# A change to a kernel

A Trainium2 kernel in Tile. Each change is traced through the code before it is run; then its result is given, and at the end why.

## The inputs

From the reference program:

~~~python
kernel_name = 'mk_hybrid_d1_jaxref_r4_43a904'
~~~

The reference program's inputs, by name, type and shape:

~~~text
L0_attn_a_x: float32 [2, 1024, 512]
L0_attn_a_W_qkv: float32 [1536, 512]
L0_attn_a_b_qkv: float32 [1536]
L0_attn_a_W_out: float32 [512, 512]
L0_attn_a_b_out: float32 [512]
L0_attn_b_w_qkv: float32 [512, 1536]
L0_attn_b_b_qkv: float32 [1536]
L0_attn_b_w_proj: float32 [512, 512]
L0_attn_b_b_proj: float32 [512]
L0_ffn_w_gate: float32 [2048, 512]
L0_ffn_w_up: float32 [2048, 512]
L0_ffn_w_down: float32 [512, 2048]
~~~

## The kernel

This version passes the check below. Parts that the changes do not touch are left out, as marked.

~~~python
from contextlib import ExitStack, nullcontext
import concourse.bass as bass
import concourse.tile as tile
from concourse import bass_isa, mybir
from concourse.masks import make_identity
from concourse._compat import with_exitstack
FP = mybir.dt.float32
HP = mybir.dt.float16
BF = mybir.dt.bfloat16
I32 = mybir.dt.int32
AF = mybir.ActivationFunctionType
ALU = mybir.AluOpType
AX = mybir.AxisListType
PSUM = bass.MemoryType.PSUM
DRAM = bass.MemoryType.DRAM
NB, S, C = 2, 1024, 512
HID = 2048
TB = 512
RS = 32.0 ** -0.5
NEG = -float(2.0 ** 100)
QKV_AT = [(-2.6, 0.5), (0.5, 2.2), (2.2, 5.0), (7.0, 11.5), (12.6, 16.2), (16.8, 20.2), (20.8, 24.2), (24.8, 28.2)]
S_AT, T_AT = (-1.4, -0.6), (0.1, 1.0)
RINGS = (7, 3)
LOAD_AT = -1.98
PREP2_AT = (5.0, 11.5)
SUM_J = 1
BUFS = {"xn": 2, "x1": 6, "v": 4, "p": 2, "phl": 2, "so": 3, "tmp": 2, "hl": 2, "ot": 5, "wa": 2, "gu": 3, "wd": 3, "th": 2, "gh": 4}
PREP_AT = (-1.0, 3.8)
FFN_AT = [(4, 0.0), (8, 0.9), (12, 1.55), (16, 2.9), (20, 3.55), (24, 4.9), (28, 5.55), (32, 6.9), (36, 8.01)]
QUEUES = {"split": "sync", "stage": "sync", "w1": "sync", "x": "sync", "wq": "sync", "qkst": "sync", "vst": "sync", "qkld": "sync", "vld": "sync", "mt": "sync", "wo": "sync", "wg": "sync", "wd": "sync", "out": "sync", "c": "sync"}
MANUAL = {mybir.EngineType.PE}
HI = "ap"
P_LN, P_EVAC, P_ATT, P_ATD, P_FIN = 100, 300, 200, 0, 100
XS = 1024.0
PSC = 16384.0
@with_exitstack
def tile_two_layers(ctx, tc, x, w1, bp1, bv1, bo1, w2, bp2, bv2, bo2, wgu, wd, out):
    nc = tc.nc
    pool = lambda name, bufs, **k: ctx.enter_context(tc.tile_pool(name=name, bufs=bufs, **k))
    cst = pool("cst", 1)
    lay = pool("lay", 1)
    ring = pool("ring", 1)
    st = pool("st", 2)
    xnp = pool("xn", BUFS["xn"])
    x1p = pool("x1", BUFS["x1"])
    xtp = pool("xt", 1)
    stp = pool("stg", 1)
    vp = pool("v", BUFS["v"])
    pp = pool("p", BUFS["p"])
    phl = pool("phl", BUFS["phl"])
    sop = pool("so", 1)
    tmp = pool("tmp", BUFS["tmp"])
    hlp = pool("hl", BUFS["hl"])
    otp = pool("ot", BUFS["ot"])
    wap = pool("wa", BUFS["wa"])
    gup = pool("gu", BUFS["gu"])
    wdp = pool("wd", BUFS["wd"])
    thp = pool("th", BUFS["th"])
    ghp = pool("gh", BUFS["gh"])
    drs = pool("drs", 1, space=DRAM)
# ... lines 61 to 65 left out
    QUEUE = {k: getattr(nc, v) for k, v in QUEUES.items()}
    ident = cst.tile([128, 128], FP, tag="ident", name="ident")
    make_identity(nc, ident)
    identh = cst.tile([128, 128], HP, tag="identh", name="identh")
    nc.gpsimd.tensor_copy(identh, ident)
    maskS = cst.tile([128, 640], BF, tag="maskS", name="maskS")
# ... lines 72 to 74 left out
    sel = cst.tile([8, 4, 32], HP, tag="sel", name="sel")
    nc.vector.tensor_tensor(sel, ident[0:8, 0:4].unsqueeze(2).to_broadcast([8, 4, 32]),
                            ident[0:8, 4:8].unsqueeze(2).to_broadcast([8, 4, 32]), ALU.add)
    psc = cst.tile([2, TB], HP, tag="psc", name="psc")
    nc.gpsimd.memset(psc, PSC)
    mhalf = cst.tile([128, 1], FP, tag="mhalf", name="mhalf")
    nc.gpsimd.memset(mhalf, -0.5)
    half = cst.tile([128, 1], FP, tag="half", name="half")
    nc.gpsimd.memset(half, 0.5)
    NK, NQ = RINGS
    kst = [ring.tile([128, 4, TB], HP, tag=f"k{i}", name=f"k{i}") for i in range(NK)]
    qst = [ring.tile([128, 4, TB], HP, tag=f"q{i}", name=f"q{i}") for i in range(NQ)]
    ws1 = drs.tile([8, 128, 2, 2, 512], HP, tag="ws1", name="ws1")
    ws2 = drs.tile([8, 128, 2, 2, 512], HP, tag="ws2", name="ws2")
    wsg = drs.tile([16, 128, 2, 2, 512], HP, tag="wsg", name="wsg")
    wsd = drs.tile([8, 128, 2, 2, 512], HP, tag="wsd", name="wsd")
    xmid = drs.tile([NB * S, C], FP, tag="xmid", name="xmid")
    def pow2(f, inv, a):
        n = a.shape[-1]
        t = st.tile([128, 4], FP, tag="p2", name="p2", bufs=2)
        nc.vector.tensor_scalar(t[:, :n], a, 1e-30, None, ALU.max)
        nc.vector.tensor_scalar(f.bitcast(I32), t[:, :n].bitcast(I32), 0x7F800000, None, ALU.bitwise_and)
        nc.vector.reciprocal(inv, f)
    def split_chunk(src, dst, sc, into=gup, tag="gu", hi="pp"):
        o = into.tile([128, 2, 2, 512], HP, tag=tag, name="wsplit")
        for sub in range(2):
            if hi[sub] == "a":
                nc.scalar.activation(o[:, sub, 0, :], src[:, sub, :], AF.Copy, scale=sc[sub])
            else:
                nc.gpsimd.tensor_scalar(o[:, sub, 0, :], src[:, sub, :], sc[sub], 0.0, ALU.mult, ALU.add)
            nc.vector.scalar_tensor_tensor(o[:, sub, 1, :], src[:, sub, :], sc[sub], o[:, sub, 0, :],
                                           ALU.mult, ALU.subtract)
        QUEUE["split"].dma_start(dst, o)
        return o
    def stage(src, c):
        t = wdp.tile([128, 2, 512], FP, tag="wd", name="wstage")
        QUEUE["stage"].dma_start(t, src[:, c * 1024:(c + 1) * 1024].rearrange("p (s n) -> p s n", s=2))
        return t
    def amax(dst, src):
        nc.vector.tensor_reduce(dst, src, AX.X, ALU.max, apply_absolute_value=True)
    def ssq(dst, src):
        j = tmp.tile([128, 512], FP, tag="t", name="sqj")
        for sub in range(2):
            nc.scalar.activation(j, src[:, sub, :], AF.Square, accum_out=dst[:, sub:sub + 1])
    def allmax(pk, n):
        ar = st.tile([128, 4], FP, tag="ar", name="ar")
        nc.gpsimd.partition_all_reduce(ar[:, 0:n], pk[:, 0:n], 128, bass_isa.ReduceOp.max)
        return ar
    def root(a):
        nc.gpsimd.tensor_tensor(a, a, half, ALU.pow)
    def attn_scales(am, bpt, L):
        pk = st.tile([128, 4], FP, tag="pk", name="pk")
        nc.vector.tensor_reduce(pk[:, 0:1], am[:, 0:12], AX.X, ALU.max)
        amax(pk[:, 1:2], bpt)
        ar = allmax(pk, 2)
        root(ar[:, 0:1])
        nc.vector.scalar_tensor_tensor(ar[:, 1:2], ar[:, 0:1], 512.0, ar[:, 1:2], ALU.mult, ALU.add)
        f = lay.tile([128, 2], FP, tag=f"f{L}", name=f"f{L}")
        inv = lay.tile([128, 2], FP, tag=f"inv{L}", name=f"inv{L}")
        pow2(f, inv, ar[:, 0:2])
        sc = lay.tile([128, 12], FP, tag=f"sc{L}", name=f"sc{L}")
# ... lines 136 to 145 left out
        bt = lay.tile([128, 8], FP, tag=f"bt{L}", name=f"bt{L}")
# ... lines 147 to 155 left out
    def out_scales(am, r, L):
        pk = st.tile([128, 4], FP, tag="pk", name="pko")
        nc.vector.tensor_reduce(pk[:, 0:1], am, AX.X, ALU.max)
        ar = allmax(pk, 1)
        root(ar[:, 0:1])
        f = lay.tile([128, 2], FP, tag=f"fo{L}", name=f"fo{L}")
        pow2(f[:, 0:1], f[:, 1:2], ar[:, 0:1])
        nc.vector.tensor_scalar(r["swo"], f[:, 1:2], 2.0 ** 13, None, ALU.mult)
        nc.vector.tensor_scalar(r["co"], r["fb"], f[:, 0:1], 2.0 ** -24, ALU.mult, ALU.mult)
    def load_bp(L):
        t = lay.tile([128, 12], FP, tag=f"bp{L}", name=f"bp{L}")
        nc.sync.dma_start(t, bp2 if L else bp1)
        return t
    def load_bv(L):
        r = rr[L]
        r["bv"] = lay.tile([128, 512], FP, tag="bv", name=f"bv{L}")
        nc.sync.dma_start(r["bv"], (bv2 if L else bv1).to_broadcast([128, 512]))
        nc.vector.tensor_scalar(r["bv"], r["bv"], r["s"], None, ALU.mult)
    def load_bo(L):
        rr[L]["bo"] = lay.tile([128, 512], FP, tag="bo", name=f"bo{L}")
        nc.sync.dma_start(rr[L]["bo"], (bo2 if L else bo1).to_broadcast([128, 512]))
    def view(t):
        return t.rearrange("p s n -> p (s n)").rearrange("p (s n) -> p s n", s=2)
    def load_attn1():
        bpt = load_bp(0)
        hold = []
        for c in range(8):
            if c < 4:
                t = vp.tile([128, 2, 512], FP, tag="v", name="w1v")
            else:
                t = pp.tile([128, 2, 512], FP, tag="pf", name="w1p") if c < 6 else \
                    wdp.tile([128, 2, 512], FP, tag="wd", name="w1d")
            QUEUE["w1"].dma_start(t, w1[:, c * 1024:(c + 1) * 1024].rearrange("p (s n) -> p s n", s=2))
            hold.append(t)
        return hold, bpt
    def scale_attn1(hold, bpt):
        am = lay.tile([128, 16], FP, tag="am", name="am1")
        for c in range(6):
            ssq(am[:, 2 * c:2 * c + 2], hold[c])
        r = attn_scales(am[:, 0:12], bpt, 0)
        for c in range(6, 8):
            ssq(am[:, 2 * c:2 * c + 2], hold[c])
        out_scales(am[:, 12:16], r, 0)
        r["ws"] = ws1
        return r
    def prep_attn2_units():
        u = []
        am = lay.tile([128, 16], FP, tag="am", name="am2")
        for c in range(8):
            u.append(lambda c=c: ssq(am[:, 2 * c:2 * c + 2], stage(w2, c)))
        def scales():
            r = attn_scales(am[:, 0:12], load_bp(1), 1)
            out_scales(am[:, 12:16], r, 1)
            r["ws"] = ws2
            rr[1] = r
        def split(c):
            k = rr[1]["swo"] if c >= 6 else rr[1]["sw"]
            split_chunk(stage(w2, c), ws2[c], (k, k))
        u.append(scales)
        for c in range(8):
            u.append(lambda c=c: split(c))
        return u
    def prep_ffn_units(rf):
        u = []
        for q in range(4):
            z = {}
            am = lay.tile([128, 2, 4], FP, tag=f"amf{q % 2}", name=f"amf{q}")
            amd = lay.tile([128, 4], FP, tag=f"amd{q % 2}", name=f"amd{q}")
            sc = lay.tile([128, 5], FP, tag=f"scf{q}", name=f"scf{q}")
            fd = lay.tile([128, 2], FP, tag=f"fd{q}", name=f"fd{q}")
            rf[q] = {"ct": sc[:, 3:4], "cd": sc[:, 4:5]}
            def load(q=q, z=z):
                t = stp.tile([128, 2, 2, 512], FP, tag="stg", name="wst2")
                z["t"] = [t[:, 0], t[:, 1]]
                for c in range(4):
                    src = wgu[:, (4 * q + c) * 1024:(4 * q + c + 1) * 1024].rearrange("p (s n) -> p s n", s=2)
                    if c < 2:
                        QUEUE["stage"].dma_start(z["t"][c], src)
                    else:
                        z["t"].append(stage(wgu, 4 * q + c))
            u.append(load)
            for c in range(4):
                u.append(lambda c=c, am=am, z=z: amax(am[:, :, c], z["t"][c]))
            def scales(am=am, sc=sc, q=q):
                pk = st.tile([128, 4], FP, tag="pk", name="pkf")
                nc.vector.tensor_reduce(pk[:, 0:2], am, AX.X, ALU.max)
                ar = allmax(pk, 2)
                f = lay.tile([128, 2], FP, tag=f"ff{q % 2}", name="ff")
                inv = lay.tile([128, 2], FP, tag=f"invf{q % 2}", name="invf")
                pow2(f, inv, ar[:, 0:2])
                nc.vector.tensor_scalar(sc[:, 0:2], inv, 2.0 ** 13, None, ALU.mult)
                nc.vector.tensor_scalar(sc[:, 3:4], f[:, 0:1], 2.0 ** -24, None, ALU.mult)
                nc.vector.tensor_scalar(sc[:, 4:5], f[:, 0:1], f[:, 1:2], 2.0 ** -8, ALU.mult, ALU.mult)
            u.append(scales)
            for c in range(4):
                u.append(lambda c=c, z=z, sc=sc, q=q: split_chunk(z["t"][c], wsg[4 * q + c], (sc[:, 0:1], sc[:, 1:2]),
                                                                  hi=HI))
            def down1(z=z, amd=amd, q=q):
                z["d"] = [stage(wd, 2 * q + c) for c in range(2)]
                for c in range(2):
                    ssq(amd[:, 2 * c:2 * c + 2], z["d"][c])
            def down2(z=z, amd=amd, sc=sc, fd=fd):
                pk = st.tile([128, 4], FP, tag="pk", name="pkd")
                nc.vector.tensor_reduce(pk[:, 0:1], amd, AX.X, ALU.max)
                ar = allmax(pk, 1)
                root(ar[:, 0:1])
                pow2(fd[:, 0:1], fd[:, 1:2], ar[:, 0:1])
                nc.vector.tensor_scalar(sc[:, 2:3], fd[:, 1:2], 2.0 ** 13, None, ALU.mult)
                nc.vector.tensor_scalar(sc[:, 4:5], sc[:, 4:5], fd[:, 0:1], None, ALU.mult)
            u += [down1, down2]
            for c in range(2):
                u.append(lambda c=c, z=z, sc=sc, q=q: split_chunk(z["d"][c], wsd[2 * q + c], (sc[:, 2:3], sc[:, 2:3]),
                                                                  hi=HI))
        return u
    def ahead(offset):
        return tc.high_priority(offset) if offset else nullcontext()
    def three(ps, lhs, rhs, n):
        m = 3 * n
        i = 0
        for k in range(n):
            if k:
                yield
            for a, b in ((0, 0), (0, 1), (1, 0)):
                nc.tensor.matmul(ps, lhsT=lhs(k, a), rhs=rhs(k, b), start=(i == 0), stop=(i == m - 1))
                i += 1
    def steps_of(w, n, f):
        it = []
        def step():
            if not it:
                it.append(f())
            next(it[0], None)
        return [(w / n, step)] * n
    def norm(src):
        with ahead(P_LN):
            s6 = st.tile([128, 6], FP, tag="s6", name="s6", bufs=3)
            nc.vector.bn_stats(s6, src)
            mv = st.tile([128, 2], FP, tag="mv", name="mv", bufs=3)
            nc.vector.bn_aggr(mv, s6)
            a = st.tile([128, 2], FP, tag="lna", name="lna", bufs=3)
            nc.vector.tensor_scalar(a[:, 0:1], mv[:, 0:1], -1.0, None, ALU.mult)
            nc.vector.tensor_scalar(a[:, 1:2], mv[:, 1:2], 1e-5, None, ALU.add)
            rs = st.tile([128, 1], FP, tag="lnr", name="lnr", bufs=3)
            nc.gpsimd.tensor_tensor(rs, a[:, 1:2], mhalf, ALU.pow)
            xn = xnp.tile([128, 512], FP, tag="xn", name="xn")
            nc.gpsimd.tensor_scalar(xn, src, a[:, 0:1], rs, ALU.add, ALU.mult)
        return xn
    def turn(xn, xT, tt):
        with ahead(P_LN):
            ps = psS.tile([128, 4, 128], FP, tag="s", name="psx")
            for k in range(4):
                nc.tensor.transpose(ps[:, k, :], xn[:, k * 128:(k + 1) * 128], ident)
            cols = slice(tt * 128, (tt + 1) * 128)
            nc.scalar.activation(xT[:, :, 0, cols], ps, AF.Copy, scale=XS)
            nc.vector.scalar_tensor_tensor(xT[:, :, 1, cols], ps, XS, xT[:, :, 0, cols], ALU.mult, ALU.subtract)
    steps = [(L, b, k) for L in range(2) for b in range(NB) for k in range(2)]
    K, Q, V, O, QD, VD = {}, {}, {}, {}, {}, {}
    def row0(n):
        L, b, k = steps[n]
        return b * S + k * TB
    def load_x(n, tt, into, tag):
        src = x if steps[n][0] == 0 else xmid
        xt = into.tile([128, 512], FP, tag=tag, name="xin")
        QUEUE["x"].dma_start(xt, src[row0(n) + tt * 128: row0(n) + (tt + 1) * 128, :])
        return xt
    def split(dst, t):
        nc.gpsimd.tensor_scalar(dst[:, 0, :], t, 1.0, 0.0, ALU.mult, ALU.add)
        nc.gpsimd.tensor_tensor(dst[:, 1, :], t, dst[:, 0, :], ALU.subtract)
    def qkv(n, given=None):
        u = []
        z = {}
        def ln(tt):
            z["xn", tt] = norm(given["x"][tt] if given else load_x(n, tt, xnp, "xin"))
        def lnt(tt):
            if tt == 0:
                z["xT"] = xtp.tile([128, 4, 2, TB], HP, tag="xtq", name=f"xtq{n}")
            turn(z["xn", tt], z["xT"], tt)
        def weights(c):
            if given:
                return given["w"](c)
            t = wap.tile([128, 2, 2, 512], HP, tag="wa", name="wqkv")
            QUEUE["wq"].dma_start(t, rr[steps[n][0]]["ws"][c])
            return t
        def qk(g, which):
            r = rr[steps[n][0]]
            if which == 0:
                z["w", g] = weights(g)
            xT, w = z["xT"], z["w", g]
            ps = psD.tile([128, 512], FP, tag="d", name="psqk")
            yield from three(ps, lambda k, a: w[:, which, a, k * 128:(k + 1) * 128],
                  lambda k, a: xT[:, k, a, :], 4)
            t = tmp.tile([128, 512], FP, tag="t", name="qkt")
            with ahead(P_EVAC):
                nc.scalar.activation(t, ps, AF.Identity, scale=r["cq" if which == 0 else "ck"],
                                     bias=r["bias"][:, 2 * g + which:2 * g + which + 1])
            hl = hlp.tile([128, 2, 512], HP, tag="hl", name="hl")
            split(hl, t)
            d = drr.tile([4, 2, 32, 512], HP, tag="qd", name="qd")
            QUEUE["qkst"].dma_start(d[:, 0, :, :], hl[:, 0, :])
            QUEUE["qkst"].dma_start(d[:, 1, :, :], hl[:, 1, :])
            QD[n, g, which] = d
        def v(tt):
            r = rr[steps[n][0]]
            if tt == 0:
                if steps[n][1:] == (0, 0):
                    load_bv(steps[n][0])
                z["wv"] = [weights(4), weights(5)]
                VD[n] = drr.tile([128, 4, 2, 512], HP, tag="vd", name="vd", bufs=4)
            xT, wv = z["xT"], z["wv"]
            ps = psD.tile([128, 512], FP, tag="d", name="psv")
            yield from three(ps, lambda k, a: xT[:, k, a, tt * 128:(tt + 1) * 128],
                  lambda k, a: wv[k // 2][:, k % 2, a, :], 4)
            t = tmp.tile([128, 512], FP, tag="t", name="vt")
            with ahead(P_EVAC):
                nc.vector.scalar_tensor_tensor(t, ps, r["ck"], r["bv"], ALU.mult, ALU.add)
            hl = hlp.tile([128, 2, 512], HP, tag="hl", name="hlv")
            split(hl, t)
            QUEUE["vst"].dma_start(VD[n][:, tt], hl)
        a = [(0.25, lambda tt=tt: ln(tt)) for tt in range(4)]
        b = [(0.25, lambda tt=tt: lnt(tt)) for tt in range(4)]
        u += [a[0], a[1], b[0], a[2], b[1], a[3], b[2], b[3]]
        for g in range(4):
            for w in range(2):
                u += steps_of(1, 4, lambda g=g, w=w: qk(g, w))
            if g == 1:
                for tt in range(4):
                    u += steps_of(1, 4, lambda tt=tt: v(tt))
        return u
    def load_qk(n, g):
        for which in range(2):
            d = QD.pop((n, g, which))
            both = d.rearrange("h r d n -> (r d) h n")
            hi = d[:, 0, :, :].rearrange("h d n -> d h n")
            if which == 0:
                q = qst[(4 * n + g) % NQ]
                Q[n, g] = q
                QUEUE["qkld"].dma_start(q[0:64, :, :], both)
                QUEUE["qkld"].dma_start(q[64:96, :, :], hi)
            else:
                kk = kst[(4 * n + g) % NK]
                K[n, g] = kk
                QUEUE["qkld"].dma_start(kk[0:32, :, :], hi)
                QUEUE["qkld"].dma_start(kk[32:96, :, :], both)
    def load_v(n, i):
        if i == 0:
            V[n] = []
        t = vp.tile([128, 4, 2, 256], HP, tag="v", name=f"v{n}_{i}")
        QUEUE["vld"].dma_start(t, VD[n][:, :, :, i * 256:(i + 1) * 256])
        V[n].append(t)
    ST = {}
    def s_unit(n, g, i, p):
        L, b, blk = steps[n]
        r, nk = rr[L], blk + 1
        if (n, g) not in ST:
            ST[n, g] = [st.tile([128, 4, 4, 2], FP, tag="bst", name="bst"),
                        st.tile([128, 4, 4, 2], FP, tag="sst", name="sst")]
        bst, sst = ST[n, g]
        q = Q[n, g]
        kk = K[n - nk + 1 + p, g]
        diag = p == nk - 1
        w = (i + 1) * 128 if diag else 512
        msk = maskS[:, 640 - w:640] if diag else maskS[:, 0:512]
        for h in range(4):
            if h:
                yield
            ps = psS.tile([128, 512], FP, tag="s", name="pss")
            with ahead(P_ATT):
                nc.tensor.matmul(ps[:, :w], lhsT=q[0:96, h, i * 128:(i + 1) * 128],
                                 rhs=kk[0:96, h, 0:w], start=True, stop=True)
            so = sop.tile([128, 512], FP, tag="so", name="so", bufs=BUFS["so"])
            bb = bst[:, i, h, p:p + 1]
            with ahead(P_ATD):
                nc.vector.tensor_tensor_reduce(out=so[:, :w], in0=ps[:, :w], in1=msk, op0=ALU.add,
                                               op1=ALU.min, scale=r["nal"], scalar=3.0e38, accum_out=bb)
                nc.scalar.activation(so[:, :w], so[:, :w], AF.Exp, scale=-1.0, bias=bb,
                                     accum_out=sst[:, i, h, p:p + 1])
    def s_fin(n, g):
        L, b, blk = steps[n]
        r, nk = rr[L], blk + 1
        bst, sst = ST[n, g]
        q = Q[n, g]
        m = st.tile([128, 4, 2, 4], HP, tag="mr", name="mr")
        m1, m2 = m[:, :, 0, :], m[:, :, 1, :]
        with ahead(P_FIN):
            if nk == 2:
                bm = st.tile([128, 4, 4], FP, tag="bm", name="bm")
                nc.vector.tensor_tensor(bm, bst[:, :, :, 0], bst[:, :, :, 1], ALU.min)
            else:
                bm = bst[:, :, :, 0]
            nc.vector.tensor_scalar(m1, bm, r["cm"], None, ALU.mult)
            nc.vector.scalar_tensor_tensor(m2, bm, r["cm"], m1, ALU.mult, ALU.subtract)
        yield
        with ahead(P_FIN):
            mt = rows(m, "mt")
            for t in range(2):
                QUEUE["mt"].dma_start(q[96 + t:97 + t, :, :], mt[4 * t:4 * t + 4, :])
        ST[n, g] = (bst, sst, m1, m2)
    def rows(m, tag):
        pm = psT.tile([8, 4, 128], HP, tag="s", name="pm")
        for i in range(4):
            nc.tensor.transpose(pm[:, i, :], m[:, i].rearrange("p t h -> p (t h)"), identh)
        mt = st.tile([8, TB], HP, tag=tag, name="mt", bufs=2 if tag == "mt" else 1)
        nc.scalar.copy(mt, pm.rearrange("p a b -> p (a b)"))
        return mt
    def s_sum(n, g):
# ... lines 460 to 462 left out
        bh = st.tile([128, 4, 4], FP, tag="bh", name="bh")
        nc.vector.tensor_tensor(bh, m1, m2, ALU.add)
        dl = st.tile([128, nk, 4, 4], FP, tag=f"dl{nk}", name="dl")
# ... lines 466 to 468 left out
        sm = st.tile([128, 4, 4], FP, tag="sm", name="sm")
# ... lines 470 to 474 left out
        ri = st.tile([128, 4, 2, 4], HP, tag="ri", name="ri")
# ... lines 476 to 480 left out
        prb = psT.tile([128, 512], FP, tag="s", name="prb")
        nc.tensor.matmul(prb, lhsT=sel.rearrange("p a b -> p (a b)"), rhs=rt, start=True, stop=True)
        rb = tmp.tile([128, 512], FP, tag="rb", name="rb", bufs=1)
        nc.scalar.activation(rb, prb, AF.Copy, scale=2.0 ** -28)
        ST[n, g] = rb
    PA, PH, LAST = {}, {}, {}
    def geo(n, j):
        dj = j - 4 * steps[n][2]
        q0 = dj * 128 if dj > 0 else 0
        return dj, q0, 512 - q0
    def t_unit(n, g, j):
# ... lines 492 to 496 left out
        hl = phl.tile([128, 2, 4, 512], HP, tag="phl", name="phl")
        PH[n, g, j] = hl
        for hp in range(2):
            pf = pp.tile([128, 2, 512], FP, tag="pf", name="pf")
            for h2 in range(2):
# ... lines 502 to 504 left out
                pt = psT.tile([128, 512], FP, tag="s", name="pst")
# ... lines 506 to 517 left out
    def av_unit(n, g, j):
        blk = steps[n][2]
        nj = 4 * (blk + 1)
        if j == 0:
            PA[n, g] = psA.tile([128, 512], FP, tag="a", name="pa")
        pa = PA[n, g]
        dj, q0, w = geo(n, j)
        hl = PH.pop((n, g, j))
# ... lines 526 to 535 left out
    def av_end(n, g):
        of = tmp.tile([128, 512], FP, tag="t", name="of")
        nc.vector.tensor_tensor(of, PA.pop((n, g)), ST.pop((n, g)), ALU.mult)
        o = otp.tile([128, 2, 512], HP, tag="o", name=f"o{n}_{g}")
        nc.gpsimd.tensor_scalar(o[:, 0, :], of, 1.0, 0.0, ALU.mult, ALU.add)
        LAST[n] = nc.gpsimd.tensor_tensor(o[:, 1, :], of, o[:, 0, :], ALU.subtract)
        O[n, g] = o
    def s_stream(k):
        n, g = k // 4, k % 4
        nk = steps[n][2] + 1
        u = []
        for i in range(4):
            for p in range(nk):
                u += steps_of(4, 4, lambda i=i, p=p: s_unit(n, g, i, p))
        return u + steps_of(2, 2, lambda: s_fin(n, g))
    def t_stream(k):
        n, g = k // 4, k % 4
        nj = 4 * (steps[n][2] + 1)
        u = []
        extra = steps_of(1, 3, lambda: s_sum(n, g))
        for j in range(nj + 1):
            t = steps_of(4, 4, lambda j=j: t_unit(n, g, j)) if j < nj else []
            v = steps_of(2, 3, lambda j=j: av_unit(n, g, j - 1)) if j else []
            u += t + v
            if extra and j >= SUM_J:
                u += [extra.pop(0)] if j < nj - 1 else extra
                if j >= nj - 1:
                    extra = []
        u.append((0.1, lambda: av_end(n, g)))
        return u
    def ffn(n, rf):
        L, b, k = steps[n]
        src = x if L == 0 else xmid
        dst = out if L == 1 else xmid
        z = {"x1": [], "wo": [], "gh": [], "wd": []}
        u = []
        def proj(tt):
# ... lines 573 to 575 left out
            if tt == 0:
                z["xT"] = xtp.tile([128, 4, 2, TB], HP, tag="xtf", name=f"xtf{n}")
                for i in range(2):
                    t = gup.tile([128, 2, 2, 512], HP, tag="gu", name="wo")
                    QUEUE["wo"].dma_start(t, r["ws"][6 + i])
                    z["wo"].append(t)
            wo = z["wo"]
            xr = x1p.tile([128, 512], FP, tag="x1", name="x1")
            QUEUE["x"].dma_start(xr, src[row0(n) + tt * 128: row0(n) + (tt + 1) * 128, :])
            with tc.issue_after(LAST[n].ins):
                nc.gpsimd.tensor_tensor(xr, xr, r["bo"], ALU.add)
            ps = psD.tile([128, 512], FP, tag="d", name="pso")
            yield from three(ps, lambda k, a: O[n, k][:, a, tt * 128:(tt + 1) * 128],
                  lambda k, a: wo[k // 2][:, k % 2, a, :], 4)
            with ahead(P_EVAC):
                nc.vector.scalar_tensor_tensor(xr, ps, r["co"], xr, ALU.mult, ALU.add)
            z["x1"].append(xr)
            z["xn", tt] = norm(xr)
        def gate_up(qt, c):
            xT = z["xT"]
            w = gup.tile([128, 2, 2, 512], HP, tag="gu", name="wgut")
            QUEUE["wg"].dma_start(w, wsg[4 * qt + c])
            pg = psD.tile([128, 512], FP, tag="d", name="pg")
            yield from three(pg, lambda k, a: w[:, 0, a, k * 128:(k + 1) * 128], lambda k, a: xT[:, k, a, :], 4)
            th = thp.tile([128, 512], FP, tag="th", name="th")
            with ahead(P_EVAC):
                nc.scalar.activation(th, pg, AF.Tanh, scale=rf[qt]["ct"])
                nc.vector.scalar_tensor_tensor(th, th, 1.0, pg, ALU.add, ALU.mult)
            yield
            pu = psD.tile([128, 512], FP, tag="d", name="pu")
            yield from three(pu, lambda k, a: w[:, 1, a, k * 128:(k + 1) * 128], lambda k, a: xT[:, k, a, :], 4)
            with ahead(P_EVAC):
                nc.vector.scalar_tensor_tensor(th, th, 2.0 ** -52, pu, ALU.mult, ALU.mult)
            hl = ghp.tile([128, 2, 512], HP, tag="gh", name="gh")
            nc.gpsimd.tensor_scalar(hl[:, 0, :], th, 1.0, 0.0, ALU.mult, ALU.add)
            nc.vector.tensor_tensor(hl[:, 1, :], th, hl[:, 0, :], ALU.subtract)
            z["gh"].append(hl)
        def down(qt, tt):
            if tt == 0:
                z["wds"] = []
                for i in range(2):
                    t = wdp.tile([128, 2, 2, 512], HP, tag="wd", name="wdt")
                    QUEUE["wd"].dma_start(t, wsd[2 * qt + i])
                    z["wds"].append(t)
            gh, wds, x1 = z["gh"][4 * qt:4 * qt + 4], z["wds"], z["x1"][tt]
            ps = psD.tile([128, 512], FP, tag="d", name="psd")
            yield from three(ps, lambda k, a: gh[k][:, a, tt * 128:(tt + 1) * 128],
                  lambda k, a: wds[k // 2][:, k % 2, a, :], 4)
            with ahead(P_EVAC):
                nc.vector.scalar_tensor_tensor(x1, ps, rf[qt]["cd"], x1, ALU.mult, ALU.add)
            if qt == 3:
                QUEUE["out"].dma_start(dst[row0(n) + tt * 128: row0(n) + (tt + 1) * 128, :], x1)
        for tt in range(4):
            u.append(steps_of(1, 4, lambda tt=tt: proj(tt)))
        for tt in range(4):
            u.append([(0.25, lambda tt=tt: turn(z["xn", tt], z["xT"], tt))])
        for qt in range(4):
            for c in range(4):
                u.append(steps_of(2, 8, lambda qt=qt, c=c: gate_up(qt, c)))
            for tt in range(4):
                u.append(steps_of(1, 4, lambda qt=qt, tt=tt: down(qt, tt)))
        return u
    xs0 = [load_x(0, tt, x1p, "x1") for tt in range(4)]
    hold, bpt1 = load_attn1()
    for kk in kst:
        QUEUE["c"].dma_start(kk[96:98, :, :], psc.unsqueeze(1).to_broadcast([2, 4, TB]))
    rr = [None, None]
    N = len(steps)
    NS = 4 * N
    rf = {}
    def split1(c):
        k = rr[0]["swo"] if c >= 6 else rr[0]["sw"]
        return split_chunk(hold[c], ws1[c], (k, k), wap, "wa", hi="aa")
    line = []
    def put(lo, hi, u, rank):
        tot = sum(w for w, _ in u)
        a = 0
        for w, f in u:
            line.append((lo + (hi - lo) * (a + 0.5 * w) / tot, rank, len(line), f))
            a += w
    def one(u):
        return [(1, f) for f in u]
    def scale1():
        rr[0] = scale_attn1(hold, bpt1)
    for n in range(N):
        u = qkv(n, {"x": xs0, "w": split1} if n == 0 else None)
        lo, hi = QKV_AT[n]
        if n == 0:
            put(-3.0, -2.9, u[:8], 0)
            put(-2.8, -2.7, one([scale1]), 0)
            u = u[8:]
        put(lo, hi, u, 2)
        ends = [t for t, _, _, _ in line[-len(u):]][-48:][3::4]
        for g in range(4):
            done = ends[2 * g + 1 if g < 2 else 2 * g + 5]
            t = max(4 * n + g + LOAD_AT, done + 0.01)
            put(t, t, one([lambda n=n, g=g: load_qk(n, g)]), 3)
        for i in range(2):
            t = max(4 * n - 0.9 + i, ends[7] + 0.01)
            put(t, t, one([lambda n=n, i=i: load_v(n, i)]), 3)
    for k in range(NS):
        n, g = k // 4, k % 4
        put(k + S_AT[0], k + S_AT[1], s_stream(k), 0)
        put(k + T_AT[0], k + T_AT[1], t_stream(k), 1)
    put(-0.3, -0.1, one([lambda: split1(6), lambda: split1(7)]), 2)
    put(*PREP_AT, one(prep_ffn_units(rf)), 4)
    put(*PREP2_AT, one(prep_attn2_units()), 4)
    fq = []
    for n in range(N):
        u = ffn(n, rf)
        p, t, rest = u[0:4], u[4:8], u[8:]
        d = [fq.pop() for _ in range(4)][::-1] if n else []
        head = p[0:2] + [t[0], p[2], t[1], p[3], t[2], t[3]]
        if d:
            head = [p[0], d[0], p[1], d[1], t[0], p[2], d[2], t[1], p[3], d[3], t[2], t[3]]
        fq += head + rest
    fq = [e for u in fq for e in u]
    ftot = sum(w for w, _ in fq) / N
    done = 0.0
    for w, f in fq:
        i = 0
        while done / ftot >= FFN_AT[i + 1][1]:
            i += 1
        (t0, f0), (t1, f1) = FFN_AT[i:i + 2]
        t = t0 + (t1 - t0) * (done / ftot - f0) / (f1 - f0)
        put(t + 0.01, t + 0.01, [(1, f)], 2)
        done += w
    with tc.manual_schedule(engines=MANUAL) if MANUAL else nullcontext():
        for _, _, _, f in sorted(line, key=lambda t: t[:3]):
            f()
_INS = ["x", "w1", "bp1", "bv1", "bo1", "w2", "bp2", "bv2", "bo2", "wgu", "wd"]
def _attn_layout(wt, b, wo):
    import numpy as np
    t = wt.reshape(4, 128, 3, 4, 128)
    qk = t[:, :, 0:2].transpose(1, 3, 2, 0, 4).reshape(128, 4096)
    v = t[:, :, 2].transpose(1, 0, 2, 3).reshape(128, 2048)
    o = wo.reshape(4, 128, 512).transpose(1, 0, 2).reshape(128, 2048)
    w = np.ascontiguousarray(np.concatenate([qk, v, o], axis=1))
    b3 = b.reshape(3, 4, 128)
    bp = np.concatenate([b3[0:2].transpose(2, 1, 0).reshape(128, 8), b3[2].transpose(1, 0)], axis=1)
    return w, np.ascontiguousarray(bp), np.ascontiguousarray(b[1024:].reshape(1, 512))
def kernel(**inputs):
    import numpy as np
# ... lines 719 to 723 left out
    gu = np.stack([a["L0_ffn_w_gate"], a["L0_ffn_w_up"]]).reshape(2, 16, 128, 4, 128)
    wgu = np.ascontiguousarray(gu.transpose(4, 1, 0, 3, 2).reshape(128, 16 * 1024))
    wd = np.ascontiguousarray(a["L0_ffn_w_down"].T.reshape(16, 128, 512).transpose(1, 0, 2).reshape(128, 8192))
# ... lines 727 to 735 left out
    args = [nc.dram_tensor(n, arrays[n].shape, mybir.dt.from_np(arrays[n].dtype), kind="ExternalInput").ap()
            for n in _INS]
    o = nc.dram_tensor("out", (NB * S, C), FP, kind="ExternalOutput").ap()
# ... lines 739 to 743 left out
~~~

## The check

Each version is built for the chip and then run in the instruction-level simulator with its race detector on. The run must end, and the outputs must be finite and agree with the reference within bounds. A version can fail by a data race, a semaphore race, a deadlock, NaN or inf, wrong values, a read of memory that it has not written, or a refusal by the build. The simulator fills memory that was never written with NaN and refuses most reads of bytes that still belong to an earlier tile. Tile gives a tile its slot at its first write; tiles of one tag take their slots in the order in which the code first writes them, while other ready work may be reordered; a deadlock over slots is found when the kernel is built.

## Change 1, to the kernel above

~~~diff
--- before.py
+++ after.py
@@ -18,14 +18,16 @@
 TB = 512
 RS = 32.0 ** -0.5
 NEG = -float(2.0 ** 100)
-QKV_AT = [(-2.6, 0.5), (0.5, 2.2), (2.2, 5.0), (7.0, 11.5), (12.6, 16.2), (16.8, 20.2), (20.8, 24.2), (24.8, 28.2)]
+QKV_AT = [(-2.5, 1.3), (2, 2), (2.2, 5.0), (7.0, 11.5), (12.6, 16.2), (16.8, 20.2), (20.8, 24.2), (24.8, 28.2)]
 S_AT, T_AT = (-1.4, -0.6), (0.1, 1.0)
 RINGS = (7, 3)
 LOAD_AT = -1.98
-PREP2_AT = (5.0, 11.5)
+PREP2_AT = (8.2, 13.5)
 SUM_J = 1
-BUFS = {"xn": 2, "x1": 6, "v": 4, "p": 2, "phl": 2, "so": 3, "tmp": 2, "hl": 2, "ot": 5, "wa": 2, "gu": 3, "wd": 3, "th": 2, "gh": 4}
-PREP_AT = (-1.0, 3.8)
+FIN_D, LN_W = 0.08, 0.4
+HEAD = "p0 d0 p1 d1 p2 t0 d2 p3 t1 d3 t2 t3"
+BUFS = {"xq": 2, "xf": 2, "x1": 6, "v": 4, "p": 2, "phl": 2, "so": 3, "tmp": 2, "hl": 2, "ot": 5, "wa": 2, "gu": 3, "wd": 3, "th": 2, "gh": 4}
+PREP_AT = (0.0, 3.0)
 FFN_AT = [(4, 0.0), (8, 0.9), (12, 1.55), (16, 2.9), (20, 3.55), (24, 4.9), (28, 5.55), (32, 6.9), (36, 8.01)]
 QUEUES = {"split": "sync", "stage": "sync", "w1": "sync", "x": "sync", "wq": "sync", "qkst": "sync", "vst": "sync", "qkld": "sync", "vld": "sync", "mt": "sync", "wo": "sync", "wg": "sync", "wd": "sync", "out": "sync", "c": "sync"}
 MANUAL = {mybir.EngineType.PE}
@@ -41,7 +43,8 @@
     lay = pool("lay", 1)
     ring = pool("ring", 1)
     st = pool("st", 2)
-    xnp = pool("xn", BUFS["xn"])
+    xqp = pool("xq", BUFS["xq"])
+    xfp = pool("xf", BUFS["xf"])
     x1p = pool("x1", BUFS["x1"])
     xtp = pool("xt", 1)
     stp = pool("stg", 1)
@@ -215,58 +218,56 @@
         for c in range(8):
             u.append(lambda c=c: split(c))
         return u
-    def prep_ffn_units(rf):
-        u = []
-        for q in range(4):
-            z = {}
-            am = lay.tile([128, 2, 4], FP, tag=f"amf{q % 2}", name=f"amf{q}")
-            amd = lay.tile([128, 4], FP, tag=f"amd{q % 2}", name=f"amd{q}")
-            sc = lay.tile([128, 5], FP, tag=f"scf{q}", name=f"scf{q}")
-            fd = lay.tile([128, 2], FP, tag=f"fd{q}", name=f"fd{q}")
-            rf[q] = {"ct": sc[:, 3:4], "cd": sc[:, 4:5]}
-            def load(q=q, z=z):
-                t = stp.tile([128, 2, 2, 512], FP, tag="stg", name="wst2")
-                z["t"] = [t[:, 0], t[:, 1]]
-                for c in range(4):
-                    src = wgu[:, (4 * q + c) * 1024:(4 * q + c + 1) * 1024].rearrange("p (s n) -> p s n", s=2)
-                    if c < 2:
-                        QUEUE["stage"].dma_start(z["t"][c], src)
-                    else:
-                        z["t"].append(stage(wgu, 4 * q + c))
-            u.append(load)
-            for c in range(4):
-                u.append(lambda c=c, am=am, z=z: amax(am[:, :, c], z["t"][c]))
-            def scales(am=am, sc=sc, q=q):
-                pk = st.tile([128, 4], FP, tag="pk", name="pkf")
-                nc.vector.tensor_reduce(pk[:, 0:2], am, AX.X, ALU.max)
-                ar = allmax(pk, 2)
-                f = lay.tile([128, 2], FP, tag=f"ff{q % 2}", name="ff")
-                inv = lay.tile([128, 2], FP, tag=f"invf{q % 2}", name="invf")
-                pow2(f, inv, ar[:, 0:2])
-                nc.vector.tensor_scalar(sc[:, 0:2], inv, 2.0 ** 13, None, ALU.mult)
-                nc.vector.tensor_scalar(sc[:, 3:4], f[:, 0:1], 2.0 ** -24, None, ALU.mult)
-                nc.vector.tensor_scalar(sc[:, 4:5], f[:, 0:1], f[:, 1:2], 2.0 ** -8, ALU.mult, ALU.mult)
-            u.append(scales)
-            for c in range(4):
-                u.append(lambda c=c, z=z, sc=sc, q=q: split_chunk(z["t"][c], wsg[4 * q + c], (sc[:, 0:1], sc[:, 1:2]),
-                                                                  hi=HI))
-            def down1(z=z, amd=amd, q=q):
-                z["d"] = [stage(wd, 2 * q + c) for c in range(2)]
-                for c in range(2):
-                    ssq(amd[:, 2 * c:2 * c + 2], z["d"][c])
-            def down2(z=z, amd=amd, sc=sc, fd=fd):
-                pk = st.tile([128, 4], FP, tag="pk", name="pkd")
-                nc.vector.tensor_reduce(pk[:, 0:1], amd, AX.X, ALU.max)
-                ar = allmax(pk, 1)
-                root(ar[:, 0:1])
-                pow2(fd[:, 0:1], fd[:, 1:2], ar[:, 0:1])
-                nc.vector.tensor_scalar(sc[:, 2:3], fd[:, 1:2], 2.0 ** 13, None, ALU.mult)
-                nc.vector.tensor_scalar(sc[:, 4:5], sc[:, 4:5], fd[:, 0:1], None, ALU.mult)
-            u += [down1, down2]
-            for c in range(2):
-                u.append(lambda c=c, z=z, sc=sc, q=q: split_chunk(z["d"][c], wsd[2 * q + c], (sc[:, 2:3], sc[:, 2:3]),
-                                                                  hi=HI))
-        return u
+    class Prep:
+        def __init__(self, q):
+            self.q = q
+            self.am = lay.tile([128, 2, 4], FP, tag=f"amf{q % 2}", name=f"amf{q}")
+            self.amd = lay.tile([128, 4], FP, tag=f"amd{q % 2}", name=f"amd{q}")
+            self.sc = lay.tile([128, 5], FP, tag=f"scf{q}", name=f"scf{q}")
+            self.fd = lay.tile([128, 2], FP, tag=f"fd{q}", name=f"fd{q}")
+            self.t, self.d, self.w = [], [], []
+            rf[q] = {"ct": self.sc[:, 3:4], "cd": self.sc[:, 4:5]}
+        def load(self, c):
+            if c < 2:
+                if c == 0:
+                    self.st = stp.tile([128, 2, 2, 512], FP, tag="stg", name="wst2")
+                self.t.append(self.st[:, c])
+                src = wgu[:, (4 * self.q + c) * 1024:(4 * self.q + c + 1) * 1024]
+                QUEUE["stage"].dma_start(self.t[c], src.rearrange("p (s n) -> p s n", s=2))
+            else:
+                self.t.append(stage(wgu, 4 * self.q + c))
+        def loadd(self, i):
+            self.d.append(stage(wd, 2 * self.q + i))
+        def amax(self, c):
+            amax(self.am[:, :, c], self.t[c])
+        def scales(self):
+            q, sc = self.q, self.sc
+            pk = st.tile([128, 4], FP, tag="pk", name="pkf")
+            nc.vector.tensor_reduce(pk[:, 0:2], self.am, AX.X, ALU.max)
+            ar = allmax(pk, 2)
+            f = lay.tile([128, 2], FP, tag=f"ff{q % 2}", name="ff")
+            inv = lay.tile([128, 2], FP, tag=f"invf{q % 2}", name="invf")
+            pow2(f, inv, ar[:, 0:2])
+            nc.vector.tensor_scalar(sc[:, 0:2], inv, 2.0 ** 13, None, ALU.mult)
+            nc.vector.tensor_scalar(sc[:, 3:4], f[:, 0:1], 2.0 ** -24, None, ALU.mult)
+            nc.vector.tensor_scalar(sc[:, 4:5], f[:, 0:1], f[:, 1:2], 2.0 ** -8, ALU.mult, ALU.mult)
+        def split(self, c):
+            sc = self.sc
+            self.w.append(split_chunk(self.t[c], wsg[4 * self.q + c], (sc[:, 0:1], sc[:, 1:2]), hi=HI))
+        def sum(self, i):
+            ssq(self.amd[:, 2 * i:2 * i + 2], self.d[i])
+        def scaled(self):
+            sc, fd = self.sc, self.fd
+            pk = st.tile([128, 4], FP, tag="pk", name="pkd")
+            nc.vector.tensor_reduce(pk[:, 0:1], self.amd, AX.X, ALU.max)
+            ar = allmax(pk, 1)
+            root(ar[:, 0:1])
+            pow2(fd[:, 0:1], fd[:, 1:2], ar[:, 0:1])
+            nc.vector.tensor_scalar(sc[:, 2:3], fd[:, 1:2], 2.0 ** 13, None, ALU.mult)
+            nc.vector.tensor_scalar(sc[:, 4:5], sc[:, 4:5], fd[:, 0:1], None, ALU.mult)
+        def splitd(self, i):
+            k = self.sc[:, 2:3]
+            self.w.append(split_chunk(self.d[i], wsd[2 * self.q + i], (k, k), hi=HI))
     def ahead(offset):
         return tc.high_priority(offset) if offset else nullcontext()
     def three(ps, lhs, rhs, n):
@@ -285,7 +286,7 @@
                 it.append(f())
             next(it[0], None)
         return [(w / n, step)] * n
-    def norm(src):
+    def norm(src, xn):
         with ahead(P_LN):
             s6 = st.tile([128, 6], FP, tag="s6", name="s6", bufs=3)
             nc.vector.bn_stats(s6, src)
@@ -296,7 +297,6 @@
             nc.vector.tensor_scalar(a[:, 1:2], mv[:, 1:2], 1e-5, None, ALU.add)
             rs = st.tile([128, 1], FP, tag="lnr", name="lnr", bufs=3)
             nc.gpsimd.tensor_tensor(rs, a[:, 1:2], mhalf, ALU.pow)
-            xn = xnp.tile([128, 512], FP, tag="xn", name="xn")
             nc.gpsimd.tensor_scalar(xn, src, a[:, 0:1], rs, ALU.add, ALU.mult)
         return xn
     def turn(xn, xT, tt):
@@ -320,18 +320,21 @@
     def split(dst, t):
         nc.gpsimd.tensor_scalar(dst[:, 0, :], t, 1.0, 0.0, ALU.mult, ALU.add)
         nc.gpsimd.tensor_tensor(dst[:, 1, :], t, dst[:, 0, :], ALU.subtract)
+    WQ = {}
     def qkv(n, given=None):
-        u = []
         z = {}
         def ln(tt):
-            z["xn", tt] = norm(given["x"][tt] if given else load_x(n, tt, xnp, "xin"))
+            xt = given["x"][tt] if n == 0 else load_x(n, tt, xqp, "xq")
+            z["xn", tt] = norm(xt, xt)
         def lnt(tt):
             if tt == 0:
-                z["xT"] = xtp.tile([128, 4, 2, TB], HP, tag="xtq", name=f"xtq{n}")
+                z["xT"] = xtp.tile([128, 4, 2, TB], HP, tag="xtf" if n == 1 else "xtq", name=f"xtq{n}")
             turn(z["xn", tt], z["xT"], tt)
         def weights(c):
-            if given:
-                return given["w"](c)
+            if n < 2:
+                if n == 0:
+                    WQ[c] = given["w"](c)
+                return WQ[c]
             t = wap.tile([128, 2, 2, 512], HP, tag="wa", name="wqkv")
             QUEUE["wq"].dma_start(t, rr[steps[n][0]]["ws"][c])
             return t
@@ -372,14 +375,9 @@
             QUEUE["vst"].dma_start(VD[n][:, tt], hl)
         a = [(0.25, lambda tt=tt: ln(tt)) for tt in range(4)]
         b = [(0.25, lambda tt=tt: lnt(tt)) for tt in range(4)]
-        u += [a[0], a[1], b[0], a[2], b[1], a[3], b[2], b[3]]
-        for g in range(4):
-            for w in range(2):
-                u += steps_of(1, 4, lambda g=g, w=w: qk(g, w))
-            if g == 1:
-                for tt in range(4):
-                    u += steps_of(1, 4, lambda tt=tt: v(tt))
-        return u
+        qks = [[steps_of(1, 4, lambda g=g, w=w: qk(g, w)) for w in range(2)] for g in range(4)]
+        vs = [steps_of(1, 4, lambda tt=tt: v(tt)) for tt in range(4)]
+        return [a[0], a[1], b[0], a[2], b[1], a[3], b[2], b[3]], qks, vs
     def load_qk(n, g):
         for which in range(2):
             d = QD.pop((n, g, which))
@@ -547,7 +545,7 @@
         for i in range(4):
             for p in range(nk):
                 u += steps_of(4, 4, lambda i=i, p=p: s_unit(n, g, i, p))
-        return u + steps_of(2, 2, lambda: s_fin(n, g))
+        return u
     def t_stream(k):
         n, g = k // 4, k % 4
         nj = 4 * (steps[n][2] + 1)
@@ -590,11 +588,14 @@
             with ahead(P_EVAC):
                 nc.vector.scalar_tensor_tensor(xr, ps, r["co"], xr, ALU.mult, ALU.add)
             z["x1"].append(xr)
-            z["xn", tt] = norm(xr)
+            z["xn", tt] = norm(xr, xfp.tile([128, 512], FP, tag="xf", name="xn"))
         def gate_up(qt, c):
             xT = z["xT"]
-            w = gup.tile([128, 2, 2, 512], HP, tag="gu", name="wgut")
-            QUEUE["wg"].dma_start(w, wsg[4 * qt + c])
+            if n == 0:
+                w = prep[qt].w[c]
+            else:
+                w = gup.tile([128, 2, 2, 512], HP, tag="gu", name="wgut")
+                QUEUE["wg"].dma_start(w, wsg[4 * qt + c])
             pg = psD.tile([128, 512], FP, tag="d", name="pg")
             yield from three(pg, lambda k, a: w[:, 0, a, k * 128:(k + 1) * 128], lambda k, a: xT[:, k, a, :], 4)
             th = thp.tile([128, 512], FP, tag="th", name="th")
@@ -612,8 +613,8 @@
             z["gh"].append(hl)
         def down(qt, tt):
             if tt == 0:
-                z["wds"] = []
-                for i in range(2):
+                z["wds"] = prep[qt].w[4:6] if n == 0 else []
+                for i in range(2 if n else 0):
                     t = wdp.tile([128, 2, 2, 512], HP, tag="wd", name="wdt")
                     QUEUE["wd"].dma_start(t, wsd[2 * qt + i])
                     z["wds"].append(t)
@@ -630,10 +631,23 @@
         for tt in range(4):
             u.append([(0.25, lambda tt=tt: turn(z["xn", tt], z["xT"], tt))])
         for qt in range(4):
+            pre = [[] for _ in range(5)]
+            if n == 0:
+                p = prep[qt]
+                pre[0] = ([lambda p=p: p.split(0)] if qt == 0 else []) + [lambda p=p: p.split(1), lambda p=p: p.split(2)]
+                pre[1] = [lambda p=p: p.split(3), lambda p=p: p.loadd(1), lambda p=p: p.sum(0), lambda p=p: p.sum(1)]
+                pre[2] = [p.scaled, lambda p=p: p.splitd(0)]
+                pre[3] = [lambda p=p: p.splitd(1)]
+                if qt < 3:
+                    o = prep[qt + 1]
+                    pre[2] += [lambda o=o, c=c: o.load(c) for c in range(3)]
+                    pre[3] += [lambda o=o: o.load(3), lambda o=o: o.loadd(0)]
+                    pre[3] += [lambda o=o, c=c: o.amax(c) for c in range(4)]
+                    pre[4] = [o.scales, lambda o=o: o.split(0)]
             for c in range(4):
-                u.append(steps_of(2, 8, lambda qt=qt, c=c: gate_up(qt, c)))
+                u.append([(0, f) for f in pre[c]] + steps_of(2, 8, lambda qt=qt, c=c: gate_up(qt, c)))
             for tt in range(4):
-                u.append(steps_of(1, 4, lambda qt=qt, tt=tt: down(qt, tt)))
+                u.append([(0, f) for f in pre[4] if tt == 0] + steps_of(1, 4, lambda qt=qt, tt=tt: down(qt, tt)))
         return u
     xs0 = [load_x(0, tt, x1p, "x1") for tt in range(4)]
     hold, bpt1 = load_attn1()
@@ -645,7 +659,8 @@
     rf = {}
     def split1(c):
         k = rr[0]["swo"] if c >= 6 else rr[0]["sw"]
-        return split_chunk(hold[c], ws1[c], (k, k), wap, "wa", hi="aa")
+        ring = (gup, "gu") if c in (4, 5) else (wap, "wa")
+        return split_chunk(hold[c], ws1[c], (k, k), *ring, hi="aa")
     line = []
     def put(lo, hi, u, rank):
         tot = sum(w for w, _ in u)
@@ -657,37 +672,46 @@
         return [(1, f) for f in u]
     def scale1():
         rr[0] = scale_attn1(hold, bpt1)
+    parts = [qkv(n, {"x": xs0, "w": split1} if n == 0 else None) for n in range(N)]
+    put(-3.0, -2.9, parts[0][0], 0)
+    put(-2.8, -2.7, one([scale1]), 0)
+    put(-2.69, -2.6, parts[1][0], 0)
+    last = {}
     for n in range(N):
-        u = qkv(n, {"x": xs0, "w": split1} if n == 0 else None)
+        if n == 1:
+            continue
         lo, hi = QKV_AT[n]
-        if n == 0:
-            put(-3.0, -2.9, u[:8], 0)
-            put(-2.8, -2.7, one([scale1]), 0)
-            u = u[8:]
+        if n:
+            put(lo - LN_W, lo, parts[n][0], 0)
+        u = []
+        ms = (0, 1) if n == 0 else (n,)
+        for g in range(4):
+            for m in ms:
+                u += parts[m][1][g][0] + parts[m][1][g][1]
+                last[m, g] = parts[m][1][g][1][-1][1]
+            if g == 1:
+                for m in ms:
+                    u += [e for v in parts[m][2] for e in v]
+                    last[m, "v"] = parts[m][2][3][-1][1]
         put(lo, hi, u, 2)
-        ends = [t for t, _, _, _ in line[-len(u):]][-48:][3::4]
-        for g in range(4):
-            done = ends[2 * g + 1 if g < 2 else 2 * g + 5]
-            t = max(4 * n + g + LOAD_AT, done + 0.01)
-            put(t, t, one([lambda n=n, g=g: load_qk(n, g)]), 3)
-        for i in range(2):
-            t = max(4 * n - 0.9 + i, ends[7] + 0.01)
-            put(t, t, one([lambda n=n, i=i: load_v(n, i)]), 3)
     for k in range(NS):
         n, g = k // 4, k % 4
         put(k + S_AT[0], k + S_AT[1], s_stream(k), 0)
+        (_, f), _ = steps_of(2, 2, lambda n=n, g=g: s_fin(n, g))
+        put(k + S_AT[1], k + S_AT[1], one([f]), 0)
+        put(k + S_AT[1] + FIN_D, k + S_AT[1] + FIN_D, one([f]), 0)
         put(k + T_AT[0], k + T_AT[1], t_stream(k), 1)
     put(-0.3, -0.1, one([lambda: split1(6), lambda: split1(7)]), 2)
-    put(*PREP_AT, one(prep_ffn_units(rf)), 4)
+    prep = [Prep(q) for q in range(4)]
+    put(*PREP_AT, one([lambda c=c: prep[0].load(c) for c in range(4)] + [lambda: prep[0].loadd(0)]
+                      + [lambda c=c: prep[0].amax(c) for c in range(4)] + [prep[0].scales]), 4)
     put(*PREP2_AT, one(prep_attn2_units()), 4)
     fq = []
     for n in range(N):
         u = ffn(n, rf)
         p, t, rest = u[0:4], u[4:8], u[8:]
         d = [fq.pop() for _ in range(4)][::-1] if n else []
-        head = p[0:2] + [t[0], p[2], t[1], p[3], t[2], t[3]]
-        if d:
-            head = [p[0], d[0], p[1], d[1], t[0], p[2], d[2], t[1], p[3], d[3], t[2], t[3]]
+        head = [{"p": p, "t": t, "d": d}[e[0]][int(e[1])] for e in HEAD.split() if d or e[0] != "d"]
         fq += head + rest
     fq = [e for u in fq for e in u]
     ftot = sum(w for w, _ in fq) / N
@@ -700,6 +724,36 @@
         t = t0 + (t1 - t0) * (done / ftot - f0) / (f1 - f0)
         put(t + 0.01, t + 0.01, [(1, f)], 2)
         done += w
+    groups = []
+    for e in sorted((e for e in line if e[1] == 2), key=lambda t: t[:3]):
+        if groups and groups[-1][-1][3] is e[3]:
+            groups[-1].append(e)
+        else:
+            same = [q for q in groups[-40:] if q[0][3] is e[3]]
+            if same:
+                same[0].append(e)
+            else:
+                groups.append([e])
+    line = [e for e in line if e[1] != 2]
+    ends = {}
+    starts = [q[0][0] for q in groups if len(q) > 1]
+    m = 0
+    for q in groups:
+        t0 = q[0][0]
+        t1 = t0
+        if len(q) > 1:
+            m += 1
+            t1 = starts[m] if m < len(starts) else t0 + 0.1
+        for i, e in enumerate(q):
+            line.append((t0 + (t1 - t0) * i / len(q), 2, len(line), e[3]))
+        ends[q[0][3]] = line[-1][0]
+    for n in range(N):
+        for g in range(4):
+            t = max(4 * n + g + LOAD_AT, ends[last[n, g]] + 0.005)
+            put(t, t, one([lambda n=n, g=g: load_qk(n, g)]), 3)
+        for i in range(2):
+            t = max(4 * n - 0.9 + i, ends[last[n, "v"]] + 0.005)
+            put(t, t, one([lambda n=n, i=i: load_v(n, i)]), 3)
     with tc.manual_schedule(engines=MANUAL) if MANUAL else nullcontext():
         for _, _, _, f in sorted(line, key=lambda t: t[:3]):
             f()
~~~

### Trace

1. Hunks in order.
- Constants: QKV_AT, PREP_AT and PREP2_AT move; FIN_D, LN_W and HEAD are new. Tag "xn" becomes "xq" and "xf", two buffers each; "gu" stays 3, "wd" 3, "wa" 2.
- Pools: `xnp` becomes `xqp` and `xfp`.
- `prep_ffn_units` becomes class `Prep`, with tiles in "stg", "wd" and "gu"; `self.w` keeps split outputs.
- `norm` takes its destination.
- `qkv`: step 0 and step 1 share `WQ`; step 1's xT goes to tag "xtf"; units come back in parts.
- `s_stream` drops `s_fin`, which is put separately.
- `proj` normalises into "xf". `gate_up` and `down` for n = 0 read `prep[qt].w` instead of reloading.
- `ffn` for n = 0 gains zero-weight `pre` units.
- `split1` puts chunks 4 and 5 in "gu".
- The main loop merges steps 0 and 1, builds head from HEAD, regroups rank 2 and computes loads from `ends`.

2. In-place norm. `norm(xt, xt)` reads `src` in bn_stats and then writes it in the last gpsimd instruction, elementwise over the same bytes. The statistics read comes before the write on a tracked tile, so Tile orders it. The four "x1" tiles of xs0 are released after their transposes. "xq" in order a0 a1 b0 a2 b1 a3: a2 needs xq0, last read by b0, which is earlier. Closed by `[a[0], a[1], b[0], a[2], b[1], a[3], b[2], b[3]]`.

3. Does sharing of `WQ` read before a write? The order per g is m = 0 then m = 1; `qk(g, 0)` of n = 0 fills `WQ[g]`, and n = 1 reads it next. "wa" holds two: chunk 6 takes the slot of chunk 0 after both steps have read it. Chunks 4 and 5 sit in "gu" while eight v units read them. split1(6) and (7) at -0.3 and -0.1 have only their DMA as reader. The names are written first in each case.

4. Hold tiles. hold[0..3] have the four "v" slots. load_v(0) comes after step 0's v, by when split1(0) and (1) have been issued; load_v(1) is at 3.1 or later, after split1(3) (g = 3 lies within -2.5..1.3). hold[4], hold[5] in "pf" are split with the first v unit, before T at 0.1. No cycle appears here.

5. xT of step 1 is in "xtf", one buffer. ffn(0) first writes "xtf" after 4, when qkv(1) has ended (1.3 plus the tail). PE order places those reads earlier.

6. "wd" ring for prep, 3 slots. load(2)→A, load(3)→B, loadd(0)→C; loadd(1) needs A, last read by split(2), which is in pre[0]. The next quarter: load(2) takes B after split(3), load(3) takes C after splitd(0), loadd(0) takes A after splitd(1), all issued earlier. "stg" for the next quarter needs split(0) and split(1), also earlier. w1's chunks 6 and 7 leave "wd" at -0.3..-0.1, before the prep loads from 0.0. That ring drains.

7. "gu" ring for ffn(0), 3 slots A, B, C. w1 chunks 4 and 5 are done long before. wo(0) takes two at proj(0); split(0) may take the third; split(1) and split(2) take the wo slots after p3, which is earlier. Call the quarter's split(0..2) A, B, C up to naming. split(3) is in pre[1], after gate_up(0): A. splitd(0) in pre[2], after gate_up(1): B. splitd(1) in pre[3], after gate_up(2): C. pre[4] `o.split(0)` takes A, after gate_up(3). The next split(1) and split(2) take B and C after the downs. Quarters 0, 1 and 2 therefore run.

8. Quarter 3, where pre[4] is empty: w3 in A, wd halves in B and C. These are `z["wds"] = prep[qt].w[4:6] if n == 0`, made by `split_chunk(self.d[i], ...)` with default `into=gup, tag="gu"`. Question: who frees B and C, and who asks next? They are read by all four `down(3, tt)` through `wds[k // 2]`, so both are held until down(3, 3).

9. For n = 1, `d = [fq.pop() for _ in range(4)][::-1]` takes exactly down(3, 0..3) of n = 0, and HEAD is "p0 d0 p1 d1 p2 t0 d2 p3 t1 d3 t2 t3". So proj(0) of n = 1 stands ahead of every one of those downs. At its first step it allocates `for i in range(2): t = gup.tile(... tag="gu", name="wo")`. The first wo gets A, free after gate_up(3, 3). The second needs B or C.

10. Does p0 need the second wo? `wo[k // 2]` at k = 2 and 3 is wo[1]. The matmuls of p0 with k = 2 wait for the load of wo[1], which waits for B or C, which wait for the matmuls of d3.

11. Can the tensor engine run d0..d3 first? `MANUAL = {mybir.EngineType.PE}` and `tc.manual_schedule(engines=MANUAL)` keep that engine in the order of the code. The regrouping does not change it: each group's entries lie from its own t0 up to the next multi-step group's start, so all four steps of p0 precede d0. TensorE starts and completes matmuls in program order, per the Trainium skill's TensorE page, so a blocked k = 2 holds d0..d3 behind it.

12. Could another "gu" user have left a free slot, or a different layout? Among the other users are the attn2 splits. p0 of n = 1 stands at fraction 49/53 = 0.925 (49 = 53 less the four downs), at time 8 + 4·0.025/0.65 ≈ 8.15, before PREP2 at 8.2. There are three slots whatever their names; two are held by the wd halves, and two more are demanded. Four into three does not fit. In the version before, the wd halves were loaded into "wd", and gate_up's "gu" tiles were all spent by then, so the same order of p0 and d0 had at least two free slots.

13. Remaining places. `s_fin` split into two calls of the same step: the first computes m1 and m2, the second transposes and writes rows 96 and 97 of q; FIN_D of 0.08 puts the second at k - 0.52, before T at k + 0.1. load_qk times come from `ends`, after the last qk step, so `QD.pop` finds its key. The ring depth of `drr` and the PSUM pools stand in lines left out; no verdict is drawn from them.

14. Weighing. Steps 2 to 7 show no fault. Steps 8 to 12 give a cycle on every schedule: p0(1) k = 2 → wo[1] → a "gu" slot → d3(0) → the tensor engine's order → p0(1). It does not depend on timing. Such a slot deadlock is found when the kernel is built, before any values are computed. The forecast is a deadlock.

Verdict before the run: it deadlocks (chance of passing: 4 in 100).

### Result

The version deadlocked.

~~~text
DeadlockException: Deadlock detected!
Tile x1_5960 (needed by I-5961, InstDMACopy from kernel.py::582) is waiting for a slot of tag 'x1' (without tag= or offset=, a tile's tag is its name) of pool 'x1' (bufs=6); all of that tag's slots are held by x1_2551, x1_2603, x1_2690, x1_2777, x1_5705, x1_5829.
Tile bv1_9395 (needed by I-9396, InstDMACopy from kernel.py::175) is waiting for a slot of tag 'bv' of pool 'lay' (bufs=1); all of that tag's slots are held by bv0_633.
Tile bo1_14205 (needed by I-14206, InstDMACopy from kernel.py::179) is waiting for a slot of tag 'bo' of pool 'lay' (bufs=1); all of that tag's slots are held by bo0_2544.
Tile wqkv_5922 (needed by I-5923, InstDMACopy from kernel.py::339) is waiting for a slot of tag 'wa' of pool 'wa' (bufs=2); all of that tag's slots are held by wqkv_5517, wqkv_5920.
Tile wstage_6306 (needed by I-6307, InstDMACopy from kernel.py::114) is waiting for a slot of tag 'wd' of pool 'wd' (bufs=3); all of that tag's slots are held by wstage_5808, wstage_5978, wstage_6152.
Tile wo_5703 (needed by I-5704, InstDMACopy from kernel.py::578) is waiting for a slot of tag 'gu' of pool 'gu' (bufs=3); all of that tag's slots are held by wo_5701, wsplit_5475, wsplit_5602.
If the tiles on a line above must be live at the same time, raise bufs= for their tag or give some of them another tag.
  line 793, in kernel: with tile.TileContext(nc, schedule_with_timeline_sim=True) as tc:
~~~

## Trying a fix

Steps 8 to 12 found it: wo_5703 is the second wo of p0 for n = 1; wsplit_5475 and wsplit_5602 are the quarter-3 wd halves, wo_5701 the first wo. The other lines queue behind. The downs must precede p0 there.

~~~diff
--- before.py
+++ after.py
@@ -712,5 +712,6 @@
         p, t, rest = u[0:4], u[4:8], u[8:]
         d = [fq.pop() for _ in range(4)][::-1] if n else []
-        head = [{"p": p, "t": t, "d": d}[e[0]][int(e[1])] for e in HEAD.split() if d or e[0] != "d"]
+        order = sorted(HEAD.split(), key=lambda e: n == 1 and e[0] != "d")
+        head = [{"p": p, "t": t, "d": d}[e[0]][int(e[1])] for e in order if d or e[0] != "d"]
         fq += head + rest
     fq = [e for u in fq for e in u]
~~~

The stable sort gives n = 1 the head d0 d1 d2 d3 p0 p1 p2 t0 p3 t1 t2 t3, so both wd halves leave "gu" before either wo is requested. No bytes are added, and "wd" stays clear for the attn2 stages. Four "x1" slots also drain before p0. "o" has five slots; p3 ends near 9.1, before O of step 2, group 1, near 10. Later faults and left-out PSUM or DRAM depths remain the risk. Chance of passing: 77 in 100.

The patched version passed the check.

The pass confirms the cause and cures the fault: the downs in n = 1's head stand first in the tensor engine's order (not run on a chip). It gives up `HEAD`'s interleaving there. Three phrases are too strong. "before either wo is requested": only PE keeps code order, so the first wo can take the free "gu" slot earlier. "Four "x1" slots also drain before p0": the output DMAs that release the slots are not held ahead of the matmuls of p0. "must precede p0": enough "gu" slots would also break the cycle, if SBUF has room.

## Why change 1 failed

A ring must hold every tile that is live at once, and where an engine keeps code order, the wait for a tile that its work needs may not depend on work that stands later on that engine. This comes from the code: `split_chunk`'s default `into=gup`, and `MANUAL = {mybir.EngineType.PE}`. Before the change the halves were loaded into "wd", so "gu" had room under the same order of p0 and d0.

On a chip. The build stops while the instructions are being ordered, so no program exists and nothing reaches a chip.

The trace in hindsight. The forecast was right, and by the real cause; steps 8 to 12 decided it. Recounted: 4 + 1 + 32 + 16 = 53, 49/53 = 0.925, and about 8.15 for p0, or 8.16 with the 0.01 that `put(t + 0.01, ...)` adds, ahead of `PREP2_AT` at 8.2. Step 3 is off in at least two details. It gives the outputs of split1(6) and split1(7) only their DMA as reader, but the subtraction in `split_chunk` also reads `o[:, sub, 0, :]`. It also sets split1(6) and split1(7) at -0.3 and -0.1, but `put` places units at the middle of their shares, so they stand at -0.25 and -0.15. Nothing rests on either.

Step 13 left `drr` and the PSUM pools to lines left out. The patched version passed, so they hid no second fault that the check finds, nor did the rest of the change.

To carry over. When a change keeps tiles in a ring instead of reloading them into another, count the ring's live tiles at the point where the next stage's first unit is placed ahead of the kept tiles' last readers. On an engine held to code order, one tile too many is a cycle if that unit's work there needs the tile.
